# A change to a kernel

A Trainium2 kernel in raw Bass. Each change is traced through the code before it is run; then its result is given, and at the end why.

## The inputs

The reference program's inputs, by name, type and shape:

~~~text
x: float32 [64, 32, 256]
ctx_1024: float32 [64, 257, 256]
mask_Bx1xS2_ik1: int32 [64, 1, 257]
L0_xattn_Wq: float32 [256, 256]
L0_xattn_bq: float32 [256]
L0_xattn_Wk: float32 [256, 256]
L0_xattn_bk: float32 [256]
L0_xattn_Wv: float32 [256, 256]
L0_xattn_bv: float32 [256]
L0_xattn_Wo: float32 [256, 256]
L0_xattn_bo: float32 [256]
L0_xattn_g0: float32 [256]
L0_xattn_beta0: float32 [256]
L0_attn_W_q: float32 [256, 256]
L0_attn_W_k: float32 [256, 256]
L0_attn_W_v: float32 [256, 256]
L0_attn_W_b: float32 [256, 4]
L0_attn_conv_w_q: float32 [256, 4]
L0_attn_conv_w_k: float32 [256, 4]
L0_attn_conv_w_v: float32 [256, 4]
L0_attn_fir_short_w: float32 [4, 64, 3]
L0_attn_fir_long_w: float32 [4, 64, 31]
L0_attn_W_fuse1: float32 [1024, 512]
L0_attn_b_fuse1: float32 [512]
L0_attn_W_fuse2: float32 [512, 16]
L0_attn_b_fuse2: float32 [16]
L0_attn_others_log_tau: float32 [4]
L0_attn_norm_w: float32 [64]
L0_attn_W_o: float32 [256, 256]
L0_ffn_W1: float32 [8, 1024, 256]
L0_ffn_W2: float32 [8, 256, 1024]
L0_ffn_Wr: float32 [8, 256]
L1_xattn_Wq: float32 [256, 256]
L1_xattn_bq: float32 [256]
L1_xattn_Wk: float32 [256, 256]
L1_xattn_bk: float32 [256]
L1_xattn_Wv: float32 [256, 256]
L1_xattn_bv: float32 [256]
L1_xattn_Wo: float32 [256, 256]
L1_xattn_bo: float32 [256]
L1_attn_Wq: float32 [1024, 256]
L1_attn_Wk: float32 [256, 256]
L1_attn_Wv: float32 [256, 256]
L1_attn_Wo: float32 [256, 1024]
L1_attn_q_norm_w: float32 [64]
L1_attn_k_norm_w: float32 [64]
L1_ffn_gate_w: float32 [16, 256]
L1_ffn_bias_e: float32 [16]
L1_ffn_up_w: float32 [16, 128, 256]
L1_ffn_down_w: float32 [16, 256, 128]
L1_ffn_shared_up: float32 [512, 256]
L1_ffn_shared_down: float32 [256, 512]
~~~

## The kernel

This version passes the check below. Parts that the changes do not touch are left out, as marked.

~~~python
from contextlib import ExitStack
import numpy as np
import concourse.bass as bass
from concourse import mybir
F32 = mybir.dt.float32
F32R = mybir.dt.float32r
I32 = mybir.dt.int32
ALU = mybir.AluOpType
ACT = mybir.ActivationFunctionType
AX = mybir.AxisListType
P = 128
B, L, D = 64, 32, 256
DC = D // P
NK = 257
ROWS = B * L
NT = ROWS // P
NP = NT // 2
BT = P // L
NG = ROWS // 512
E0, FC0 = 8, 8
BLOCK = 256
TOP_BLOCKS = ROWS // BLOCK
WIDE_BLOCKS, NARROW_BLOCKS = 2 * ROWS // BLOCK, E0 - 1
BLOCKS = WIDE_BLOCKS + NARROW_BLOCKS
CHUNKS = 2 * WIDE_BLOCKS + NARROW_BLOCKS
TABLE = CHUNKS + CHUNKS % 2
def block_chunks():
    narrow, wide, order = 2 * WIDE_BLOCKS, 0, []
    for n in range(NARROW_BLOCKS):
        order += [(narrow + n, 1), (wide, 2), (wide + 2, 2)]
        wide += 4
# ... lines 32 to 38 stand in the diff
        self.sem, self.held, self.raised = sem, held, 0
    def up(self, by=1):
        self.raised += by
        return self.sem, by
    def at(self, n):
        return self.sem, self.held + n
class Layer:
    def __init__(self, K, tag, side="left"):
        self.K, self.tag, self.side, self.ctx, self.sigs = K, tag, side, ExitStack(), []
    def __enter__(self):
        return self
    def __exit__(self, *_):
        self.close()
    def leave(self):
        self.ctx.close()
    def close(self):
        for who, s in self.sigs:
            self.K.spare.setdefault(who, []).append((s.sem, s.held + s.raised))
        self.ctx.close()
    def sb(self, name, shape, dt=F32):
        return self.ctx.enter_context(self.K.nc.sbuf_tensor(f"{self.tag}_{name}", shape, dt, side=self.side))
    def sig(self, who, name):
        spare = self.K.spare.get(who)
        sem, held = spare.pop(0) if spare else (self.K.new_sem(f"{who}_{self.tag}_{len(self.sigs)}_{name}"), 0)
        s = Sig(sem, held)
        self.sigs.append((who, s))
        return s
    def sigs_of(self, who, names):
        return [self.sig(who, n) for n in names.split()]
class Room(Layer):
    def __init__(self, Y, tag):
        super().__init__(Y.K, tag, Y.side)
        self.Y = Y
    def sig(self, who, name):
        return self.Y.sig(who, name)
class Kern:
    def __init__(self, nc, ctx, ins, out):
        self.nc, self.ctx, self.ins, self.out, self.spare = nc, ctx, ins, out, {}
    def new_sem(self, name):
        return self.ctx.enter_context(self.nc.semaphore(name))
    def sb(self, name, shape, dt=F32):
        return self.ctx.enter_context(self.nc.sbuf_tensor(name, shape, dt))
def product3(e, out, w, x, start, stop):
    (wh, wl), (xh, xl) = w, x
    e.matmul(out, wh, xh, start=start, stop=False)
    e.matmul(out, wh, xl, start=False, stop=False)
    return e.matmul(out, wl, xh, start=False, stop=stop)
def keep_clock(K, e, bank, n):
    for _ in range(n):
        e.matmul(K.ps[:, bank, :], K.ident[:, :], K.masks[:, 0:512], start=True, stop=True)
def features(w):
    return w.rearrange("(c p) m -> p c m", p=P)
def cols(t, width=P):
    return slice(t * width, (t + 1) * width)
def copy(e, out, src):
    if e.engine == mybir.EngineType.Activation:
        return e.activation(out, src, ACT.Copy)
    return e.tensor_copy(out, src)
def add_bias(e, out, src, bias):
    if e.engine == mybir.EngineType.Activation:
        return e.activation(out, src, ACT.Identity, bias=bias)
    return e.tensor_scalar(out, src, bias, None, ALU.add)
class RowStats:
    def __init__(self, Y, name):
        self.K = Y.K
        self.stats, self.aggr, self.var, self.inv = Y.sigs_of("dve", f"{name}stats {name}aggr {name}var {name}inv")
        self.root = Y.sig("act", f"{name}root")
        self.order = list(range(NT))
    def aggregate(self, e, n):
        K, t = self.K, self.order[n]
        e.wait_ge(*self.stats.at(n + 1))
        e.bn_aggr(K.mv[:, t, :], K.bn[:, t, :]).then_inc(*self.aggr.up())
    def tile(self, e, n, finished):
        K, t = self.K, self.order[n]
        e.wait_ge(*finished)
        e.bn_stats(K.bn[:, t, :], K.x[:, t, :]).then_inc(*self.stats.up())
        if n:
            self.aggregate(e, n - 1)
        if n == NT - 1:
            self.aggregate(e, n)
# ... lines 119 to 123 left out
    def act(self, e):
        K = self.K
        e.wait_ge(*self.var.at(1))
        e.activation(K.std[:, :], K.std[:, :], ACT.Sqrt).then_inc(*self.root.up())
# ... lines 128 to 155 left out
    def pe(self, e, beside=None, weights=None):
        K = self.K
        for t in range(NT + 2):
            if t < NT:
                s = t % 2
                e.wait_ge(*self.xn.at(t + 1))
                if t >= 2:
                    e.wait_ge(*self.ev.at(t - 1))
                for c in range(DC):
                    done = e.transpose(K.ps[:, s, cols(c)], self.row(t)[:, cols(c)], K.ident[:, :])
                done.then_inc(*self.tr.up())
                if beside:
                    beside(t)
            g = (t - 5) // 4
            if self.logits and t % 4 == 1 and g >= 0:
                w, _, _ = self.logits
                e.wait_ge(*weights)
                e.wait_ge(*self.ev.at(4 * g + 4))
                for c in range(DC):
                    rows = self.ring[:, 4 * g % self.RING:4 * g % self.RING + 4, c, :] if self.passing else self.xnT[:, c, cols(g, 512)]
                    done = e.matmul(K.ps[32 * g:32 * g + 32, 2, :], w[:, c, :], rows, start=(c == 0), stop=(c == DC - 1))
                done.then_inc(*self.mm.up())
        if self.logits:
            e.wait_ge(*self.out.at(1))
            for j in range(4):
                done = e.transpose(K.ps[:, 3, cols(j)], self.raw[:, cols(j)], K.ident[:, :])
            done.then_inc(*self.back.up())
    def act(self, e, beside=None):
        K = self.K
        for t in range(NT):
            e.wait_ge(*self.tr.at(t + 1))
            if self.logits and self.passing and t >= self.RING:
                e.wait_ge(*self.mm.at((t - self.RING) // 4 + 1))
            e.activation(self.passed(t) if self.passing else self.xnT[:, :, cols(t)],
                         K.ps[:, t % 2, 0:D].rearrange("p (c n) -> p c n", c=DC), ACT.Copy).then_inc(*self.ev.up())
            if beside:
                beside(t)
        if self.logits:
            e.wait_ge(*self.mm.at(NG))
            e.activation(self.raw[:, :], K.ps[:, 2, :], ACT.Copy).then_inc(*self.out.up())
class KvPlace:
    def __init__(self, Y, at, name):
        self.at, self.st, self.used = at, Y.sig("dma", name), 0
# ... lines 199 to 207 left out
        self.at = self.Y.sb("kv", [P, KEPT, KV])
# ... lines 209 to 214 left out
        self.at = at
# ... lines 216 to 219 left out
class KeysAhead:
    SLOTS, MORE = 3, 3
    BY_SYNC, TAIL, QUERIES = sum(AHEAD[:3]) + SLOTS, sum(AHEAD[:4]), sum(AHEAD[:5])
# ... lines 223 to 257 left out
    def pe(self, e, n):
        for j in range(self.formed, min(self.formed + n, self.last)):
            b, part = divmod(j, 3)
            first, banks, _ = self.host_of(j)
            s, many = self.slot_of[b], len(banks)
            ctx, out = self.ctx[s], self.K.ps[:, banks[(j - first) % many], :]
            if j == 0:
                e.wait_ge(*self.ld_w.at(48))
            if part == 0:
                e.wait_ge(*self.ld_c[s].at(16 * (len(self.before(b)) + 1)))
            if j - first >= many:
                e.wait_ge(*self.ev.at(j - many + 1))
            if part < 2:
                for c in range(DC):
                    done = e.matmul(out[:, 0:NK], self.w[:, 0, c, cols(part)], ctx[:, c, :], start=(c == 0), stop=(c == DC - 1))
            else:
                for t in range(2):
                    for c in range(DC):
                        done = e.matmul(out[:, cols(t, D)], ctx[:, c, cols(t)], self.w[:, 1, c, :],
                                        start=(c == 0), stop=(c == DC - 1))
            done.then_inc(*self.mm.up())
            self.formed = j + 1
    def wait_taken(self, e):
        e.wait_ge(*self.ev.at(self.formed))
    def act(self, e, n):
        for j in range(self.taken, min(self.taken + n, self.last)):
            b, part = divmod(j, 3)
            first, banks, kv = self.host_of(j)
            place = kv[(b - first // 3) % len(kv)]
            src = self.K.ps[:, banks[(j - first) % len(banks)], :]
            e.wait_ge(*self.mm.at(j + 1))
            if part == 0:
                place.free(e)
            if part < 2:
                done = e.activation(place.at[:, cols(part, NK)], src[:, 0:NK], ACT.Identity, bias=self.bk[:, part:part + 1])
            else:
                done = e.activation(place.at[:, 2 * NK:KV], src, ACT.Copy)
            done.then_inc(*self.ev.up())
            self.taken = j + 1
            if part == 2:
                if b + self.SLOTS < self.BY_SYNC:
                    self.load(e, b + self.SLOTS)
                e.wait_ge(*self.ev.at(j + 1))
                place.store(e, self.K.kv[b])
# ... lines 302 to 308 left out
    def pe(self, e):
        for g in range(NG):
            for m in range(DC):
                if g >= 2:
                    e.wait_ge(*self.ev[m].at(g - 1))
                for k in range(DC):
                    done = e.matmul(self.K.ps[:, 2 * (g % 2) + m, :], self.w[:, k, cols(m)], self.inT[:, k, cols(g, 512)],
                                    start=(k == 0), stop=(k == DC - 1))
                done.then_inc(*self.mm.up())
# ... lines 318 to 330 left out
    def pe(self, e):
        for t in range(NT):
            if t >= 4:
                e.wait_ge(*self.ev.at(t - 3))
            for k in range(self.kc):
                done = e.matmul(self.K.ps[:, t % 4, 0:D], self.inT[:, k, cols(t)], self.w[:, k, :],
                                start=(k == 0), stop=(k == self.kc - 1))
            done.then_inc(*self.mm.up())
# ... lines 339 to 368 left out
def cross_attention_0(K):
    I = K.ins
# ... lines 371 to 373 left out
    A.host(AHEAD[0], (6, 7), A.own)
    with Layer(K, "a0") as Y:
# ... lines 376 to 412 left out
        with K.nc.Block() as block:
# ... lines 414 to 464 left out
            def _(e):
# ... lines 466 to 599 left out
                A.pe(e, 3 * AHEAD[0])
# ... lines 601 to 729 left out
            def _(e):
# ... lines 731 to 786 left out
                A.act(e, 3 * AHEAD[0] - 2)
# ... lines 788 to 795 left out
    src, at, rows = n % 2, (SHORT, SHORT + LONG)[n // 2], cols(half, ROWS // 2)
    return e.activation(F[:, 2 + n, rows], F[:, src, rows], ACT.Copy, scale=fir[:, src, at - 1:at])
def later_tap(e, F, fir, half, n, sh):
    src, at, rows = n % 2, (SHORT, SHORT + LONG)[n // 2], cols(half, ROWS // 2)
# ... lines 800 to 810 left out
        I = self.K.ins
# ... lines 812 to 814 left out
def delta_attention(K):
    I = K.ins
    wqkv, conv, ld_1 = K.front.wqkv, K.front.conv, K.front.loaded
    with Layer(K, "b0") as Y:
# ... lines 819 to 843 left out
        A.host(AHEAD[1], (0, 1), A.own)
        A.host(AHEAD[2], (6, 7), A.own)
# ... lines 846 to 1057 left out
def delta_solve(K, ahead, a_first, tau, ltau, xnT, parts, qq, kk, f1H, F, fir, dr, rn, cb, ab, f2, bf1, bf2, lg, ld_2):
    H2 = NT // 2
    with Layer(K, "b0s") as Y:
# ... lines 1061 to 1103 left out
        with K.nc.Block() as block:
# ... lines 1105 to 1125 left out
            def _(e):
# ... lines 1127 to 1129 left out
                        e.wait_ge(*v_v.at(t - 1))
                    for h in range(H0):
                        rows = slice(64 * (h % 2), 64 * (h % 2) + 64)
                        for b in range(BT):
                            at = slice(P * t + L * b, P * t + L * b + L)
                            out, col = K.ps[L * b:L * b + L, 2 * s + h % 2, :], L * (h // 2)
                            e.matmul(out[:, col:col + L], kk[rows, h // 2, at], kk[rows, h // 2, at],
                                     start=True, stop=True)
                            e.matmul(out[:, P + col:P + col + L], kk[rows, h // 2, at], qq[rows, h // 2, at],
                                     start=True, stop=True)
                    for c in range(DC):
                        done = e.transpose(K.ps[:, 2 * s, D + c * P:D + (c + 1) * P], F[:, c, cols(t)], K.ident[:, :])
                    done.then_inc(*t_G.up())
                def outputs(t):
                    e.wait_ge(*ld_Mt[t // H2].at(16 * H2))
                    e.wait_ge(*v_v.at(t + 1))
                    if t >= 2:
                        e.wait_ge(*v_o.at(t - 1))
                    for h in range(H0):
                        for b in range(BT):
                            rows = slice(L * b, L * b + L)
                            done = e.matmul(K.ps[rows, 4 + t % 2, DV0 * h:DV0 * h + DV0], turned_M(t)[rows, h, :],
                                            dr[rows, t, DV0 * h:DV0 * h + DV0], start=True, stop=True)
                    done.then_inc(*t_o.up())
                def turn_o(t):
                    e.wait_ge(*v_o.at(t + 1))
                    if t >= 2:
                        e.wait_ge(*a_oT.at(t - 1))
                    for c in range(DC):
                        done = e.transpose(K.ps[:, 6 + t % 2, cols(c)], dr[:, t, cols(c)], K.ident[:, :])
                    done.then_inc(*t_oT.up())
                def fuse_most(g):
                    e.wait_ge(*v_fir.at((g // 2 + 1) * len(FIR_TAPS)))
                    for m in range(4):
                        if g:
                            e.wait_ge(*a_h.at(4 * g + m - 3))
                        for k in range(6):
                            e.matmul(K.ps[:, m, :], f1[:, k, cols(m)], source(k, g), start=(k == 0), stop=False)
                def fuse_rest(g):
                    e.wait_ge(*a_oT.at(4 * g + 4))
                    for m in range(4):
                        for k in range(6, 8):
                            done = e.matmul(K.ps[:, m, :], f1[:, k, cols(m)], source(k, g), start=False, stop=(k == 7))
                        done.then_inc(*t_h.up())
                def fuse_parts(first, last):
                    for n in range(first, last):
                        g, k = 2 + n // 8, n % 8
                        e.wait_ge(*v_sl.at(n + 1))
                        if g == 2:
                            e.wait_ge(*v_wl.at(k + 1))
                        for m in range(4):
                            if k == 0:
                                e.wait_ge(*a_h.at(4 * g + m - 3))
                            done = product3(e, K.ps[:, m, :], [w[:, k, cols(m)] for w in (f1H, f1L)], part(n), k == 0, k == 7)
                            if k == 7:
                                done.then_inc(*t_h.up())
                        if k < 7:
                            done.then_inc(*t_k.up())
                def logits(half):
                    for k in range(4):
                        for g in (2 * half, 2 * half + 1):
                            e.wait_ge(*a_h.at(4 * g + k + 1))
                            done = e.matmul(K.ps[32 * g:32 * g + 32, 4, :].rearrange("p (t n) -> p t n", t=4), f2[:, k, :], hid(g, k),
                                            start=(k == 0), stop=(k == 3))
                    done.then_inc(*t_lg.up())
                def logits_back():
                    e.wait_ge(*a_raw.at(1))
                    for j in range(4):
                        done = e.transpose(K.ps[:, 5, cols(j)], lgraw[:, cols(j)], K.ident[:, :])
                    done.then_inc(*t_back.up())
                def half_outputs(half):
                    for t in range(H2 * half, H2 * half + H2 + 1):
                        if t < H2 * half + H2:
                            outputs(t)
                        if t > H2 * half:
                            turn_o(t - 1)
                for t in range(NT):
                    grams(t)
                    ahead.pe(e, 2)
                e.wait_ge(*v_v.at(NT))
                e.wait_ge(*ld_f.at(16))
                ahead.pe(e, 12)
                fuse_most(0)
                ahead.pe(e, 8)
                ahead.wait_taken(e)
                half_outputs(0)
                fuse_rest(0)
                e.wait_ge(*ld_2.at(96))
                fuse_most(1)
                fuse_rest(1)
                ahead.pe(e, 6)
                fuse_parts(0, 6)
                ahead.wait_taken(e)
                half_outputs(1)
                e.wait_ge(*v_o.at(NT))
                logits(0)
                fuse_parts(6, 16)
                logits(1)
                logits_back()
            @block.scalar
            def _(e):
                def high_source(n):
                    g, k = 2 + n // 8, n % 8
                    if n == 0:
                        e.wait_ge(*t_h.at(8))
                    if n >= 2:
                        u = n - 2
                        if u % 8 == 7:
                            e.wait_ge(*t_h.at(4 * (2 + u // 8) + 4))
                        else:
                            e.wait_ge(*t_k.at(u + 1 - u // 8))
                    if 2 <= k < 6:
                        e.wait_ge(*v_fir.at(2 * len(FIR_TAPS)))
                    if k == 6:
                        e.wait_ge(*a_oT.at(4 * g + 4))
                    e.activation(part(n)[0], source(k, g), ACT.Copy).then_inc(*a_sh.up())
                def turned_o(t):
                    e.wait_ge(*t_oT.at(t + 1))
                    e.activation(qq[:, 0:2, cols(t)], K.ps[:, 6 + t % 2, 0:D].rearrange(
                        "p (c n) -> p c n", c=DC), ACT.Copy).then_inc(*a_oT.up())
                def hidden(g, ms=range(4)):
                    for m in ms:
                        e.wait_ge(*t_h.at(4 * g + m + 1))
                        if g >= 2:
                            e.wait_ge(*t_lg.at(1))
                        e.activation(hid(g, m), K.ps[:, m, :].rearrange("p (t n) -> p t n", t=4), ACT.Gelu, bias=bf1[:, m:m + 1]).then_inc(*a_h.up())
                for n in range(4):
                    first_tap(e, F, fir, 1, n).then_inc(*a_fir.up())
                    ahead.act(e, 1)
                ahead.act(e, 40)
                e.wait_ge(*ld_f.at(16))
                e.wait_ge(*t_G.at(NT))
                for k in range(8):
                    e.activation(f1H[:, k, :], f1[:, k, :], ACT.Copy).then_inc(*a_wh.up())
                    ahead.act(e, 1)
                e.wait_ge(*ld_2.at(96))
                for t in range(H2):
                    turned_o(t)
                hidden(0)
                hidden(1)
                high_source(0)
                high_source(1)
                ahead.act(e, 6)
                for n in range(2, 6):
                    high_source(n)
                for t in range(H2, NT):
                    turned_o(t)
                for n in range(6, 9):
                    high_source(n)
                hidden(2, (0, 1))
                high_source(9)
                hidden(2, (2, 3))
                for n in range(10, 16):
                    high_source(n)
                hidden(3)
                e.wait_ge(*t_lg.at(2))
                e.activation(lgraw, K.ps[:, 4, :], ACT.Copy).then_inc(*a_raw.up())
                e.activation(tau[:, :], ltau[:, :], ACT.Exp).then_inc(*a_tau.up())
            @block.vector
            def _(e):
                taps = [0]
                def fir_taps(n):
                    for k in range(taps[0], min(taps[0] + n, 2 * len(FIR_TAPS))):
                        half, j = divmod(k, len(FIR_TAPS))
                        lane, sh = FIR_TAPS[j]
                        if sh == 1:
                            e.wait_ge(*(a_fir if half else a_first).at(lane + 1))
                        else:
                            e.wait_ge(*v_fir.at(half * len(FIR_TAPS) + FIR_TAPS.index((lane, sh - 1)) + 1))
                        later_tap(e, F, fir, half, lane, sh).then_inc(*v_fir.up())
                        taps[0] += 1
                def taken(t):
                    s = t % 2
                    banks = K.ps[:, 2 * s:2 * s + 2, :]
                    e.wait_ge(*t_G.at(t + 1))
                    e.tensor_tensor(by_bank(AS[:, t, 0, :, :]), banks[:, :, 0:2 * L].rearrange("p b (c l) -> p c b l", c=2),
                                    by_bank(by_head(cb[:, t, :], L)), ALU.mult).then_inc(*v_A.up())
                    e.tensor_tensor(by_bank(AS[:, t, 1, :, :]), banks[:, :, P:P + 2 * L].rearrange("p b (c l) -> p c b l", c=2),
                                    by_bank(K.causal.unsqueeze(1).to_broadcast([P, H0, L])), ALU.mult).then_inc(*v_S.up())
                    e.tensor_tensor(heads(dr[:, t, :]), heads(banks[:, 0, D:2 * D]), by_head(ab[:, t, :], DV0), ALU.mult).then_inc(*v_v.up())
                def solve(half, first, last, beside):
                    if first == L - 1:
                        e.wait_ge(*ld_A[half].at(16 * 2 * H0))
                    for i in range(first, last - 1, -1):
                        n = L - i
                        done = (L - 1) * half + L - 1 - i
                        if done:
                            e.wait_ge(*v_M.at(done))
                        part = step[:, 0:i * n].rearrange("p (j r) -> p j r", j=i)
                        e.tensor_tensor(part, M[:, half, i, i:L].unsqueeze(1).to_broadcast([P, i, n]),
                                        A[:, half, i, 0:i].unsqueeze(2).to_broadcast([P, i, n]), ALU.mult).then_inc(*v_mul.up())
                        fir_taps(beside)
                        e.wait_ge(*v_mul.at(done + 1))
                        e.tensor_tensor(M[:, half, 0:i, i:L], M[:, half, 0:i, i:L], part, ALU.subtract).then_inc(*v_M.up())
                def outputs(t):
                    e.wait_ge(*t_o.at(t + 1))
                    e.tensor_tensor(heads(dr[:, t, :]), heads(K.ps[:, 4 + t % 2, 0:D]), by_head(rn[:, t, 0:4], DV0),
                                    ALU.mult).then_inc(*v_o.up())
                def logits():
                    e.wait_ge(*t_back.at(1))
                    e.tensor_tensor(lg[:, :, :, :].rearrange("p (g j) h n -> p j g (h n)", g=NG),
                                    K.ps[:, 5, :].rearrange("p (j g n) -> p j g n", j=4, g=NG)[:, :, :, 0:16],
                                    bf2[:, :].unsqueeze(1).unsqueeze(1).to_broadcast([P, 4, NG, 16]), ALU.add).then_inc(*v_lg.up())
                for t in range(NT):
                    taken(t)
                    fir_taps(3)
                solve(0, L - 1, 1, 1)
                solve(1, L - 1, 27, 2)
                for t in range(H2):
                    outputs(t)
                solve(1, 26, 1, 2)
                fir_taps(2 * len(FIR_TAPS))
                for n in range(6):
# ... lines 1343 to 1354 left out
def mixture_gates(K, ahead, lg, gates, tau):
    with Layer(K, "b0g") as Y:
# ... lines 1357 to 1363 left out
        with K.nc.Block() as block:
            @block.tensor
            def _(e):
                ahead.pe(e, 4)
            @block.scalar
            def _(e):
# ... lines 1370 to 1372 left out
                ahead.act(e, 4)
# ... lines 1374 to 1401 left out
def delta_mix(K, ahead, F, dr, gates, wo, nw):
    with Layer(K, "b0m") as Y:
# ... lines 1404 to 1415 left out
        with K.nc.Block() as block:
            @block.tensor
            def _(e):
                for t in range(NT):
# ... lines 1420 to 1425 left out
                    ahead.pe(e, 2 if t % 2 or t == 0 else 1)
                ahead.pe(e, 3)
                ahead.wait_taken(e)
# ... lines 1429 to 1452 left out
            def _(e):
                for t in range(NT):
# ... lines 1455 to 1458 left out
                    ahead.act(e, 2 if t % 2 or t == 0 else 1)
                ahead.act(e, 1)
                e.wait_ge(*v_eps.at(1))
                e.activation(ss[:, :, :], ss[:, :, :], ACT.Sqrt).then_inc(*a_root.up())
                ahead.act(e, 2)
# ... lines 1464 to 1543 left out
def experts_0(K):
    I = K.ins
    E, FC, H = E0, FC0, BLOCK // P
# ... lines 1547 to 1551 left out
    with Layer(K, "f0") as Y:
# ... lines 1553 to 1560 left out
        ld_r, st_r = Y.sigs_of("dma", "wr rows")
        with Room(Y, "f0r") as Z:
# ... lines 1563 to 1570 left out
            blocks, ahead = (Z.sb(n, [P, 2, E]) for n in ("blocks", "ahead"))
# ... lines 1572 to 1575 left out
            lane, chunk = (Z.sb(n, [P, 2 * NT]) for n in ("lane", "chunk"))
            lane_i = Z.sb("lanei", [P, 2 * NT], I32)
            at_lane = Z.sb("atlane", [P, 2 * NT, P], F32R)
            at_chunk = Z.sb("atchunk", [P, 2 * NT, TABLE])
            named = Z.sb("named", [P, 2 * NT, TABLE], F32R)
            middle = Z.sb("middle", [P, NT])
            passed, named_odd = (Z.sb(n, [P, BLOCKS, E]) for n in ("passed", "namedodd"))
            row_f, beyond = (Z.sb(n, [P, BLOCKS]) for n in ("rowf", "beyond"))
            A = K.keys
            A.host(AHEAD[3], (6, 7), A.own + [kv1])
            T = NormTranspose(Z, rows=xr, logits=(wr, E, rl[:, :, :]))
            R = PairRanks(Z, "e", rl[:, :, :], rank[:, :, :])
            a_exp = Z.sig("act", "exp")
            t_at, t_named = Z.sigs_of("pe", "at named")
            v_lane, v_chunk, v_at_lane, v_at_chunk, v_named, v_token = Z.sigs_of("dve", "lane chunk atlane atchunk named token")
            v_middle, v_gates = Z.sigs_of("dve", "middle gates")
            (v_max, v_sub, v_sum, v_inv, v_p, v_ch, v_count, v_over, v_blocks, v_odd, v_under, v_ahead, v_pairs, v_last, v_apart,
             v_shift, v_past, v_at, v_own, v_slot, v_passed, v_beyond, v_row, v_own2, v_gate, v_tot, v_inv2) = Z.sigs_of(
                "dve", "max sub sum inv p ch count over blocks odd under ahead pairs last apart shift past at own slot passed "
                "beyond row own2 gate tot inv2")
            def wide(t):
                return t[:, :].unsqueeze(2).to_broadcast([P, NT, E])
        raw2 = sb("raw2", [P, 2, WIDE])
        xT = [sb(f"xT{n}", [P, 2, DC, BLOCK], F32R) for n in "HL"]
        xN = sb("xN", [P, DC, P])
        hr = sb("hr", [P, 4, 2, BLOCK])
        yo = sb("yo", [P, 2, H, D])
        h = [high, sb("hL", [P, 2, FC, BLOCK], F32R)]
        w2 = [sb(f"w2{n}", [P, 2, FC, D], F32R) for n in "HL"]
        ld_x = [Y.sig("pooldma", f"x{s}") for s in range(4)]
        ld_w1, ld_w2 = ([Y.sig("pooldma", f"{n}{s}") for s in range(2)] for n in ("w1", "w2"))
        ld_g = [Y.sig("pooldma", f"g{s}") for s in range(RING)]
        st_y = [Y.sig("dma", f"y{s}") for s in range(2)]
        p_hi1, a_hi2 = Y.sig("pool", "hi1"), Y.sig("act", "hi2")
        t_T, t_h, t_y = Y.sigs_of("pe", "T h y")
        a_xT, a_r, a_h, a_y = Y.sigs_of("act", "xT silu high y")
        v_w1, v_w2, v_xT, v_l, v_x = Y.sigs_of("dve", "w1 w2 xT low x")
        place1, place2 = (t[:, :, :].rearrange("p s n -> p (s n)") for t in (raw1, raw2))
        A = K.keys
        kv2, kv3 = (KvPlace(Y, at, f"kv{n + 2}") for n, at in enumerate(
            places(place1[:, 0:2 * KV].rearrange("p (s n) -> p s n", s=2))))
        A.ctx += places(xg[:, :, :, :].rearrange("p s h d -> p (s h d)")[:, 0:A.MORE * DC * NK].rearrange(
            "p (s c k) -> p s c k", s=A.MORE, c=DC))
        first, kept = sum(AHEAD[:4]), B - KEPT
        stored = [(A.own + [kv2, kv3, kv1])[n % 5] for n in range(kept - first)]
        A.host(AHEAD[4], (0, 1, 2, 3), stored + K.late.places(kept, first + AHEAD[4]))
        yg = place2[:, 0:2 * RING * D].rearrange("p (t k n) -> p t k n", k=2, n=D)
        def flat(t, j):
            return t[:, j % 2, :, :].rearrange("p c m -> p (c m)")
        def is_wide(j):
            return HALVES[j] == 2
        def wides(j):
            return sum(is_wide(i) for i in range(j + 1))
        def rows_sent(j):
            return sum(HALVES[i] for i in range(j % 4, j + 1, 4))
        with K.nc.Block() as block:
            @block.gpsimd
            def _(e):
                def gather1(j):
                    if j >= 2 and is_wide(j - 2):
                        e.wait_ge(*v_w1.at(wides(j - 2)))
                    elif j >= 2:
                        e.wait_ge(*t_h.at(4 * (j - 1)))
                    e.indirect_dma_start(raw1[:, j % 2, :], None, I["L0_ffn_W1T"], bass.IndirectOffsetOnAxis(
                        weight_row[:, j:j + 1], 0)).then_inc(*ld_w1[j % 2].up(16))
                def gather2(j):
                    if j >= 2:
                        e.wait_ge(*v_w2.at(j - 1))
                    e.indirect_dma_start(raw2[:, j % 2, :], None, I["L0_ffn_W2T"], bass.IndirectOffsetOnAxis(
                        weight_row[:, j:j + 1], 0)).then_inc(*ld_w2[j % 2].up(16))
                def high1(j):
                    e.wait_ge(*ld_w1[j % 2].at(16 * (j // 2 + 1)))
                    if j >= 2:
                        e.wait_ge(*t_h.at(4 * (j - 1)))
                    e.tensor_copy(flat(w1[0], j), raw1[:, j % 2, :]).then_inc(*p_hi1.up())
                def gather_rows(j):
                    if j >= 4:
                        e.wait_ge(*t_T.at(j - 3))
                    for n in range(HALVES[j]):
                        e.indirect_dma_start(xg[:, j % 4, n, :], None, K.rows, bass.IndirectOffsetOnAxis(
# ... lines 1656 to 1666 stand in the diff
                    if j + 2 < BLOCKS:
                        gather_rows(j + 2)
                    if j and j + 1 < BLOCKS and is_wide(j + 1):
                        high1(j + 1)
                    if j + 1 < BLOCKS and not is_wide(j):
                        gather2(j + 1)
                    if j + 2 < BLOCKS:
                        gather1(j + 2)
                    if j + 1 < BLOCKS and is_wide(j):
                        gather2(j + 1)
                for s in range(2):
                    e.wait_ge(*st_y[s].at(16 * ((BLOCKS - s + 1) // 2)))
                e.wait_ge(*v_w2.at(BLOCKS))
                for t in range(NT):
                    if t >= RING:
                        e.wait_ge(*v_x.at(2 * (t - RING) + 2))
                    for k in range(2):
                        e.indirect_dma_start(yg[:, t % RING, k, :], None, K.outs, bass.IndirectOffsetOnAxis(
                            slot[:, k * NT + t:k * NT + t + 1], 0)).then_inc(*ld_g[t % RING].up(16))
            @block.sync
            def _(e):
                e.dma_start(wr[:, :, :], features(I["L0_ffn_Wr32"])).then_inc(*ld_r.up(16))
                for t in range(NT):
                    e.wait_ge(*T.xn.at(t + 1))
                    e.dma_start(K.rows[cols(t), :], xr[:, t, :]).then_inc(*st_r.up(16))
                    if t in (2, 8, 14):
                        A.sync(e, 1)
                A.sync(e, AHEAD[3] - 3)
                for j in range(BLOCKS):
                    if j == BLOCKS - 2:
                        e.wait_ge(*t_T.at(BLOCKS))
                        A.sync(e, A.MORE)
                    e.wait_ge(*a_y.at(j + 1))
                    e.dma_start(K.outs[FIRSTS[j] * P:(FIRSTS[j] + HALVES[j]) * P, :].rearrange("(n p) d -> p n d", p=P),
                                yo[:, j % 2, 0:HALVES[j], :]).then_inc(*st_y[j % 2].up(16))
                A.sync(e, AHEAD[4] - A.MORE)
            @block.tensor
            def _(e):
                def turn(j):
                    s = j % 2
                    e.wait_ge(*ld_x[j % 4].at(16 * rows_sent(j)))
                    if j >= 2 and is_wide(j - 2):
                        e.wait_ge(*v_xT.at(wides(j - 2)))
                    elif j >= 2:
                        e.wait_ge(*a_xT.at(j - 1))
                    for c in range(DC):
                        for n in range(HALVES[j]):
                            done = e.transpose(K.ps[:, s, c * BLOCK + n * P:c * BLOCK + (n + 1) * P], xg[:, j % 4, n, cols(c)], K.ident[:, :])
                    done.then_inc(*t_T.up())
                def hidden_narrow(j):
                    w1 = raw1[:, j % 2, :].rearrange("p (c f n) -> p c f n", c=DC, n=P)
                    e.wait_ge(*a_xT.at(j + 1))
                    e.wait_ge(*ld_w1[j % 2].at(16 * (j // 2 + 1)))
                    for q in range(4):
                        if j:
                            e.wait_ge(*a_r.at(4 * (j - 1) + q + 1))
                        for n in range(2):
                            for c in range(DC):
                                done = e.matmul(K.ps[:, 2 + q, cols(n)], w1[:, c, 2 * q + n, :], xN[:, c, :],
                                                start=(c == 0), stop=(c == DC - 1))
                        done.then_inc(*t_h.up())
                def hidden(j):
                    s = j % 2
                    e.wait_ge(*v_xT.at(wides(j)))
                    e.wait_ge(*v_w1.at(wides(j)))
                    for q in range(4):
                        if j:
                            e.wait_ge(*a_r.at(4 * (j - 1) + q + 1))
                        for n in range(2):
                            for c in range(DC):
                                done = product3(e, K.ps[:, 2 + q, cols(n, BLOCK)], [w[:, s, c, cols(2 * q + n)] for w in w1],
                                                [x[:, s, c, :] for x in xT], c == 0, c == DC - 1)
                        done.then_inc(*t_h.up())
                def outputs(j):
                    s = j % 2
                    e.wait_ge(*v_w2.at(j + 1))
                    e.wait_ge(*v_l.at(4 * j + 4))
                    if j == 0:
                        A.wait_taken(e)
                    if j >= 2:
# ... lines 1747 to 1772 left out
                A.pe(e, 3 * AHEAD[3] - 30)
# ... lines 1774 to 1784 left out
                A.pe(e, 3 * AHEAD[4])
            @block.scalar
            def _(e):
# ... lines 1788 to 1811 left out
                A.act(e, 3 * AHEAD[3] - 15)
# ... lines 1813 to 1842 left out
                A.act(e, 3 * AHEAD[4] - TAIL)
# ... lines 1844 to 1848 left out
            def _(e):
# ... lines 1850 to 1894 left out
                e.tensor_reduce(ahead[:, :, :], under[:, :, :, :], AX.X, ALU.add).then_inc(*v_ahead.up())
# ... lines 1896 to 1898 left out
                e.tensor_scalar(apart[:, :], ahead[:, 0, :], NARROW_BLOCKS - 0.5, -float(NARROW_BLOCKS + 2),
                                ALU.is_ge, ALU.mult).then_inc(*v_apart.up())
                e.tensor_tensor(last[:, :], ahead[:, 1, :], blocks[:, 1, :], ALU.add).then_inc(*v_last.up())
                e.tensor_scalar(base[:, :], ahead[:, 1, :], float(BLOCK), None, ALU.mult).then_inc(*v_last.up())
                e.wait_ge(*v_apart.at(1))
                e.wait_ge(*v_pairs.at(3))
                e.scalar_tensor_tensor(odd[:, :], ahead[:, 0, :], behind[:, 0:1], apart[:, :], ALU.add, ALU.add).then_inc(*v_apart.up())
# ... lines 1906 to 2004 left out
def cross_attention_1(K):
    I = K.ins
    HG, RV, LB, SB, RP, RAMP = 4, KEPT, 4, 6, 4, 5
    with Layer(K, "a1") as Y:
# ... lines 2009 to 2033 left out
        with Layer(K, "a1q") as Z:
# ... lines 2035 to 2039 left out
            A.host(AHEAD[5], (6, 7), K.late.places(B - AHEAD[5], B))
            beside = 3 * AHEAD[5] - 2 - RAMP
# ... lines 2042 to 2331 left out
        I = self.K.ins
# ... lines 2333 to 2366 left out
    I = K.ins
# ... lines 2368 to 2749 left out
        I = self.K.ins
# ... lines 2751 to 2753 left out
        I, s, n = self.K.ins, x % 2, self.order[x]
# ... lines 2755 to 2819 left out
def experts_1(K):
    I = K.ins
    F = K.second
    E, SH, WS, HS, RING = F.EXPERTS, F.SHARED, F.SLOTS, 12, 8
# ... lines 2824 to 3042 left out
def program(nc, ins, out):
    with ExitStack() as ctx:
# ... lines 3045 to 3053 left out
        K.before = K.sb("before", [P, 16, 16])
        K.pairs = nc.dram_tensor("pairs", (NT, P, 2, H0, L), F32, kind="Internal").ap()
        K.turned = nc.dram_tensor("turned", (2, P, L, L), F32, kind="Internal").ap()
        K.rows = nc.dram_tensor("rows", (ROWS, D), F32, kind="Internal").ap()
# ... lines 3058 to 3060 left out
        at = MASK_AT
# ... lines 3062 to 3065 left out
        K.ps = ctx.enter_context(nc.psum_tensor("ps", [P, 8, 512], F32))
# ... lines 3067 to 3091 left out
    at, n = {}, 0
    for k, v in parts.items():
        at[k] = (n, n + v.shape[1])
# ... lines 3095 to 3169 left out
~~~

## The check

Each version is built for the chip and then run in the instruction-level simulator with its race detector on. The run must end, and the outputs must be finite and agree with the reference within bounds. A version can fail by a data race, a semaphore race, a deadlock, NaN or inf, wrong values, a read of memory that it has not written, or a refusal by the build. The simulator fills memory that was never written with NaN and refuses most reads of bytes that still belong to an earlier tile.

## Change 1, to the kernel above

~~~diff
--- before.py
+++ after.py
@@ -32,7 +32,7 @@
     return order + [(c, 2) for c in range(wide, narrow, 2)]
 FIRSTS, HALVES = zip(*block_chunks())
 KV = 2 * NK + 2 * D
-AHEAD = (2, 2, 30, 11, 15, 4)
+AHEAD = (2, 2, 31, 11, 14, 4)
 KEPT = 12
 class Sig:
     def __init__(self, sem, held):
@@ -1656,11 +1656,11 @@
                             token[:, FIRSTS[j] + n:FIRSTS[j] + n + 1], 0)).then_inc(*ld_x[j % 4].up(16))
                 e.wait_ge(*v_row.at(3))
                 gather1(0)
+                gather1(1)
+                e.wait_ge(*st_r.at(16 * NT))
                 gather2(0)
-                e.wait_ge(*st_r.at(16 * NT))
                 e.wait_ge(*v_token.at(1))
                 gather_rows(0)
-                gather1(1)
                 gather_rows(1)
                 high1(1)
                 for j in range(BLOCKS):
~~~

### Trace

1. The hunks.
 - `AHEAD` goes from `(2, 2, 30, 11, 15, 4)` to `(2, 2, 31, 11, 14, 4)`. It feeds `A.host`, `BY_SYNC`, `TAIL`, banks 6/7 and 0..3, and the `mm`, `ev` and `ld_c` counts.
 - In the gpsimd block, `gather1(1)` (`raw1` slot 1, `ld_w1[1]`) moves ahead of `gather_rows(0)`, and the `st_r` wait moves ahead of `gather2(0)` (`raw2` slot 0, `ld_w2[0]`).

2. Totals. Both tuples sum to 64, which is B. `BY_SYNC` goes from 34+3=37 to 35+3=38. `TAIL` goes from 45 to 46. `QUERIES` stays 2+2+31+11+14=60. The final host still covers four batches. No batch is lost from the plan itself.

3. Does gpsimd's new order break a dependency? `gather1(1)` needs `weight_row`, guarded by `v_row.at(3)` before and after. With j=1 it takes no reuse wait. `raw1` is not among the printed tiles of room `f0r`; its declaration is left out. `high1(1)` waits on `ld_w1[1]` at 16, which this gather alone raises first. Every semaphore keeps its own order of increments.

4. `gather2(0)` is only delayed. It now follows `st_r.at(16 * NT)`. Sync raises those sixteen stores before `A.sync(e, AHEAD[3] - 3)`, and no printed producer of them needs `ld_w2[0]`. `gather_rows(0)` still follows both `st_r` and `v_token`. That reordering closes on the printed lines.

5. Do the fixed counts still form every part of host 2? `KeysAhead.pe` runs `range(self.formed, min(self.formed + n, self.last))`, three parts per batch, so 30 batches need 90 parts and 31 need 93.
 - `delta_solve` tensor: 16 trips of 2 = 32, then 12, 8, 6: 58.
 - `mixture_gates`: 4.
 - `delta_mix`: t=0 gives 2, eight odd t give 16, seven other even t give 7, and then 3: 28.
 - Sum 90, exactly the old need.

6. The scalar side: `delta_solve` 4+40+8+6 = 58, gates 4, mix 25+1+2 = 28. Again 90. All are literals, so none grows with `AHEAD[2]`. The `min` against `last` trims a surplus but creates no extra call. The calls inside `delta_attention` that form host 1's 6 parts are left out. If they stop at those 6, formed is 12+90 = 102 after `delta_mix`, while host 2 ends at 105.

7. Is the shortage made up in `experts_0`? `A.pe(e, 3 * AHEAD[3] - 30)` is 3, with 30 evidently issued in left-out lines. That makes the planned 33. From 102 this reaches 135, whereas `TAIL` 46 puts the end of host 3 at 138. Batch 45 (parts 135, 136, 137) stays unformed before the expert loop. The next printed call is `A.pe(e, 3 * AHEAD[4])`, at the end of the tensor stream.

8. Does anything need batch 45 earlier? Scalar loads contexts while `b + self.SLOTS < self.BY_SYNC`, so up to context 37. Sync then issues 1+1+1+8 = 11 loads, 38..48, all before its `a_y` loop. Context 46 reuses the slot of 45; the three `MORE` slots are added for the tail, and sync's body is left out. Reuse of that slot must follow the matmuls that read 45, namely `mm` at 138. In the old numbering the last such load was 47, over 44, whose parts ended at 135, which had been reached.

9. Consequence. Sync sits at load 46 and never enters the loop with `dma_start(K.outs...)`. `yo[:, j % 2, ...]` has two slots, so scalar's output of block 2 must have `st_y[0]`. Tensor next stalls on banks that scalar does not drain, so it never reaches the final `A.pe` that would form 135..137. This is a cycle: sync on tensor, scalar on sync, tensor on scalar.

10. Could it survive to the end instead? Even without that cycle, `A.pe(e, 3 * AHEAD[4])` adds 42 and reaches 177 where 180 is planned, and the a1 stage inherits three missing parts. The last batch would lack its parts, a stall or an unwritten read.

11. Weighing. The gpsimd reorder closes. The riskiest fact is that the 90 fixed parts match 30 batches exactly and not 31. The uncertainty is surplus calls in the left-out body of `delta_attention`, or lines there that scale with `AHEAD`. On the printed counts, the forecast is a deadlock around one of sync's last context loads in `experts_0`.

Verdict before the run: it deadlocks (chance of passing: 27 in 100).

### Result

The version failed with a data race.

~~~text
PsumBankConflict: PSUM bank conflict (core 0): Activation READ(ps) and the earlier PE WRITE(ps) both use PSUM bank 6, partitions 0-31, and nothing orders them: the earlier instruction is PE instruction #2235 and engine Activation is only synchronized with PE instructions through #2229.
Prior Instruction I-7113 :  PE Matmult out=[dt.float32@ps_set+3072:[[4096, 128], [1, 257]]] in=[dt.float32@kv_ctx_set+1285:[[1542, 128], [1, 257]], dt.float32@kv_w_set+256:[[1024, 128], [1, 128]]] start_tensor_calc=False stop_tensor_calc=True tile_size=(128, 128) tile_position=(0, 0)  update:S[pe_kv_7_kv]++1
Current Instruction I-9672 : ACT Activation wait:S[pe_kv_7_kv]>=105 out=[dt.float32@kv_kv_set+514:[[2052, 128], [1, 512]]] in=[dt.float32@ps_set+3072:[[4096, 128], [1, 512]], 0, 1, 0] func=ActivationFunctionType.Copy  update:S[act_kv_8_kv]++1
~~~

## Trying a fix

Steps 5 and 6 found it: three parts short. Part 104, Activation's wait for 105, thus slips past `wait_taken`; host 3's first part, 105 (PE #2235), takes bank 6 unwaited. Both engines must finish parts 102 to 104 in `delta_mix`, before its existing `wait_taken`.

~~~diff
--- before.py
+++ after.py
@@ -1425,5 +1425,5 @@
                     done.then_inc(*t_T.up())
                     ahead.pe(e, 2 if t % 2 or t == 0 else 1)
-                ahead.pe(e, 3)
+                ahead.pe(e, 6)
                 ahead.wait_taken(e)
                 for t in range(NT + 1):
@@ -1461,5 +1461,5 @@
                 e.wait_ge(*v_eps.at(1))
                 e.activation(ss[:, :, :], ss[:, :, :], ACT.Sqrt).then_inc(*a_root.up())
-                ahead.act(e, 2)
+                ahead.act(e, 5)
                 for t in range(NT):
                     s = t % 2
~~~

Both engines now issue 93 parts for host 2, so `wait_taken` covers part 104 before host 3 takes banks 6 and 7, and 33 more reach 138. The scalar drains the added parts after `Sqrt`, so no cycle appears on the printed lines. Left-out lines might still hold a literal tied to the old split, or the earlier `gather1(1)` might meet bytes in use; these risks look smaller than the count now mended. Chance of passing: 80 in 100.

The patched version passed the check.

The pass bears out the count, which on the tensor side takes host 1's 6 parts and 30 of host 3's from left-out lines (host 0's 6 are the printed `A.pe(e, 3 * AHEAD[0])`); the patched version was not run on a chip. The patch cures the fault and keeps every line of the change, whose gpsimd hunk no run tested alone. It makes `wait_taken` hold the tensor stream for three more parts. "Must finish ... in `delta_mix`" is too narrow: earlier calls, as in `delta_solve`, could form them.

## Why change 1 failed

The rule is in the code: `pe` waits for a bank only under `if j - first >= many`, so host 3's first two parts enter banks 6 and 7 with no wait on `ev` there, and host 2's parts in those banks must already be drained. Before the change part 102 opened the new host, after `wait_taken`. A chip can be harmed where the two accesses overlap: the PSUM page of the Trainium skill says such a collision raises an error and corrupts reads, and part 105 can also overwrite values not yet read.

The trace in hindsight. Steps 5 and 6 found the shortage. Step 7 then carried it across the host boundary as pure arithmetic: "From 102 this reaches 135". It never asked which banks parts 102 to 106 use, although step 1 had listed banks 6/7. By the printed `banks[(j - first) % many]`, parts 104 and 105 both fall in bank 6.

Steps 8 and 9 moved to a later load and called it a deadlock. That cycle rests on sync and output waits that are not printed, and on 30 parts "evidently" issued. The run stopped at the conflict first, so the cycle, which step 11 and the verdict took as the forecast, was not tested. The patched version lacks the shortage behind it: with the same 30 parts, batch 45 completes at 138.

To carry over. When a change resizes one stage of work whose per-call counts are literals, recount them. Where a part spills past the stage boundary, work out its PSUM bank and that of the next stage's first parts, which may skip the reuse wait.
